# A change to a kernel

A Trainium2 kernel in raw Bass. Each change is traced through the code before it is run; then its result is given, and at the end why.

## The inputs

From the reference program:

~~~python
kernel_name = 'mk_xattn_ffn_d2_seqx_r8_35ece4'
~~~

The reference program's inputs, by name, type and shape:

~~~text
x: float32 [16, 128, 128]
ctx_1024: float32 [16, 120, 128]
L0_xattn_Wq: float32 [128, 128]
L0_xattn_bq: float32 [128]
L0_xattn_Wk: float32 [128, 128]
L0_xattn_bk: float32 [128]
L0_xattn_Wv: float32 [128, 128]
L0_xattn_bv: float32 [128]
L0_xattn_Wo: float32 [128, 128]
L0_xattn_bo: float32 [128]
L0_xattn_w1: float32 [64, 3]
L0_xattn_b1: float32 [64]
L0_xattn_w2: float32 [64, 64]
L0_xattn_b2: float32 [64]
L0_xattn_w3: float32 [1, 64]
L0_xattn_b3: float32 [1]
L0_ffn_norm_scale: float32 [128]
L0_ffn_w_router: float32 [8, 128]
L0_ffn_w_up: float32 [8, 512, 128]
L0_ffn_w_down: float32 [8, 128, 256]
L1_xattn_Wq: float32 [8, 128, 128]
L1_xattn_bq: float32 [8, 128]
L1_xattn_Wk: float32 [8, 128, 128]
L1_xattn_bk: float32 [8, 128]
L1_xattn_Wv: float32 [8, 128, 128]
L1_xattn_bv: float32 [8, 128]
L1_xattn_Wc: float32 [128, 1024]
L1_xattn_bc: float32 [128]
L1_ffn_router_w: float32 [128, 8]
L1_ffn_router_b: float32 [8]
L1_ffn_W1: float32 [8, 128, 64]
L1_ffn_b1: float32 [8, 64]
L1_ffn_W2: float32 [8, 64, 128]
L1_ffn_b2: float32 [8, 128]
~~~

## The kernel

This version passes the check below. Parts that the changes do not touch are left out, as marked.

~~~python
import math
from contextlib import ExitStack
import numpy as np
import concourse.bass as bass
from concourse import mybir
F32 = mybir.dt.float32
F32R = mybir.dt.float32r
BF16 = mybir.dt.bfloat16
U32 = mybir.dt.uint32
ALU = mybir.AluOpType
ACT = mybir.ActivationFunctionType
AX_X = mybir.AxisListType.X
P = 128
NB, LQ, LK, D = 16, 128, 120, 128
H0, DK0 = 16, 8
DH0 = 64
# ... lines 17 to 25 left out
X_GROUPS = 4
# ... lines 27 to 59 left out
def software_pipeline(eng, stages, n=NB, peel=4):
    assert all(lag <= peel - 2 for lag, _ in stages) and (n - peel) % 2 == 0
    def step(b, parity):
        for lag, stage in stages:
            if not isinstance(b, int) or 0 <= b - lag < n:
# ... lines 65 to 79 left out
def reused(eng, sem, b, per=1):
    if not isinstance(b, int) or b >= 2:
        eng.wait_ge(sem, (b - 1) * per)
def build(nc, cols, t, out):
    with ExitStack() as ctx:
# ... lines 85 to 92 left out
        psum = ctx.enter_context(nc.psum_tensor("psum", [P, 8, 512], F32))
# ... lines 94 to 101 left out
        x = sb("x", [P, NB, D])
        ctxT = sb("ctxT", [P, NB, LK])
        qT, (vo_hi, vo_lo) = shared("qT", [P, NB, LQ], [("vo_hi", [P, H1, D], F32R), ("vo_lo", [P, H1, D], F32R)])
# ... lines 105 to 107 left out
        v0 = sb("v0", [LK, NB, D])
# ... lines 109 to 121 left out
        w4T = sb("w4T", [P, 4, D])
        upT = sb("upT", [P, NE * UP_TILES, P])
        dnT = sb("dnT", [P, NE * DN_TILES, D])
        routerT = sb("routerT", [P, NE])
        w1f = sb("w1f", [P, 3, DH0])
        w1T = sb("w1T", [3, DH0])
        w2T = sb("w2T", [DH0, DH0])
        w3c = sb("w3c", [DH0, P])
        qk1 = sb("qk1", [P, H1, D])
        vo1 = sb("vo1", [P, H1, D])
# ... lines 132 to 134 left out
        bout1 = sb("bout1", [1, D])
        router1 = sb("router1", [P, NE])
        ew1 = sb("ew1", [P, NE, F1])
        ew2 = sb("ew2", [P, H1_TILES, D])
        b2rows = sb("b2rows", [P, D])
# ... lines 140 to 143 left out
        bo0 = sb("bo0", [1, D])
        bout0 = sb("bout0", [1, D])
        bc1 = sb("bc1", [1, D])
# ... lines 147 to 149 left out
        nat0 = sb("nat0", [P, 5, D])
        wsm = sb("wsm", [P, 3 + DH0 + DH0])
# ... lines 152 to 156 left out
        mean0 = sb("mean0", [P, NB, 2])
        rstd0 = sb("rstd0", [P, NB])
        xn = sb("xn", [P, 2, D])
        xnT = sb("xnT", [P, 2, LQ])
        work, (gm_hi, gm_lo, gT_hi, gT_lo, _, up_lo) = shared("work", [P, 13552], [
            ("gm_hi", [P, SEQS, LQ], F32R), ("gm_lo", [P, SEQS, LQ], F32R), ("gT_hi", [P, P], F32R),
            ("gT_lo", [P, P], F32R), ("work_head", [P, 9456 - 2 * SEQS * LQ - 2 * P], F32),
            ("up_lo", [P, NE * UP_TILES, P], F32R)])
# ... lines 165 to 167 left out
        upN = area(W_UP, 4096).rearrange("p (t d) -> p t d", d=D)
# ... lines 169 to 172 left out
        wa, (_, up_hi, _, rows_r, _) = shared("wa", [P, 8688], [
            ("wa_head", [P, 3328], F32), ("up_hi", [P, NE * UP_TILES, P], F32R), ("wa_rows", [P, H1_TILES * P], F32),
            ("rows_r", [P, H1_TILES, P], F32R), ("wa_rest", [P, 8688 - 3328 - 4096 - 2 * H1_TILES * P], F32)])
        kexp = wa[:, 0:3840].rearrange("p (z h k) -> p z h k", z=2, h=H0)
        prob = wa[:, 3840:7680].rearrange("p (z h k) -> p z h k", z=2, h=H0)
        craw = wa[0:LK, 7680:7936].rearrange("p (z d) -> p z d", z=2)
        xc = wa[:, 7936:8432].rearrange("p (z c) -> p z c", z=2)
        qs = wa[:, 8432:8688].rearrange("p (z q) -> p z q", z=2)
        mrow = wa[:, 0:H0 * LQ].bitcast(BF16).rearrange("p (z c) -> p z c", z=2)
        vpad = wa[0:LK, 2048:3328].rearrange("p (z g c) -> p z g c", z=2, g=4)
# ... lines 183 to 201 left out
        h1 = wa[:, 0:1024].rearrange("p (z c) -> p z c", z=2)
        b2blk = wa[:, 1024:1536].rearrange("p (s d) -> p s d", s=SEQS)
        yacc = wa[:, 1536:2048].rearrange("p (s d) -> p s d", s=SEQS)
        hg = area(2048, 2048).rearrange("p (m c) -> p m c", m=H1_TILES)
        expert_rows = wa[:, 7424:7936].rearrange("p (m c) -> p m c", m=H1_TILES)
# ... lines 207 to 222 left out
        ld_x = [sem(f"ld_x{g}") for g in range(X_GROUPS)]
        consts_set = sem("consts_set")
        w0_ps, w0_sb = sem("w0_ps"), sem("w0_sb")
        wt_ps, wt_act, wt_dve = sem("wt_ps"), sem("wt_act"), sem("wt_dve")
        f_dve, f_pe, mlp_pe, mlp_act, temp_dve, l1_pe, l1_dve = (
            sem(n) for n in ("f_dve", "f_pe", "mlp_pe", "mlp_act", "temp_dve", "l1_pe", "l1_dve"))
        ln0_st, ln0_ag, ln0_eps, ln0_r = sem("ln0_st"), sem("ln0_ag"), sem("ln0_eps"), sem("ln0_r")
# ... lines 230 to 253 left out
        def _(sp):
            first = [
# ... lines 256 to 264 left out
                (wsm[0:DH0, 0:3], t["L0_xattn_w1"]),
                (wsm[0:DH0, 3:3 + DH0], t["L0_xattn_w2"]),
                (wsm[0:1, 3 + DH0:3 + 2 * DH0], t["L0_xattn_w3"]),
# ... lines 268 to 277 left out
            small_loads = [
                (b1c[0:DH0], t["L0_xattn_b1"].rearrange("(p c) -> p c", c=1)),
                (b2c[0:DH0], t["L0_xattn_b2"].rearrange("(p c) -> p c", c=1)),
# ... lines 281 to 350 left out
        WC_GROUPS = range(12, 14)
        N_GROUPS = 18
        RING_W = 4
        ACT_GROUPS = 9
        def weight_copies(ns, eng, groups):
            for g in groups:
                eng.wait_ge(wt_ps, g + 1)
                src = psum[:, g % RING_W, :].rearrange("p (i d) -> p i d", d=D)
                if g < ACT_GROUPS:
                    ns.copy(weight_groups()[g][0], src).then_inc(wt_act, 1)
                else:
                    ns.tensor_copy(weight_groups()[g][0], src).then_inc(wt_dve, 1)
        def group_copied(eng, g):
            if g < ACT_GROUPS:
                eng.wait_ge(wt_act, g + 1)
            else:
                eng.wait_ge(wt_dve, g - ACT_GROUPS + 1)
# ... lines 368 to 372 left out
        def _(act):
            for g in range(X_GROUPS):
                act.dma_start(x[:, 4 * g:4 * g + 4, :], t["x"][4 * g:4 * g + 4].rearrange("b t d -> t b d")
                              ).then_inc(ld_x[g], 16)
# ... lines 377 to 390 left out
            def a_values(b, z):
                act.wait_ge(a_qkv, b + 1)
                nc.scalar.copy(v0[:, b, :], psum[0:LK, 2, 0:D]).then_inc(a_v, 1)
# ... lines 394 to 407 left out
            weight_copies(nc.scalar, act, range(ACT_GROUPS))
            act.wait_ge(ld_w, 16 * N_W)
            act.wait_ge(mlp_pe, 1)
            nc.scalar.activation(small[0:DH0, 6, :], psum[0:DH0, 4, 0:BH], ACT.Gelu, bias=b1c[0:DH0]
                                 ).then_inc(mlp_act, 1)
            act.wait_ge(mlp_pe, 2)
            nc.scalar.activation(small[0:DH0, 7, :], psum[0:DH0, 5, 0:BH], ACT.Gelu, bias=b2c[0:DH0]
# ... lines 415 to 446 left out
            act.wait_ge(wt_dve, N_GROUPS - ACT_GROUPS)
# ... lines 448 to 451 left out
            def c_slot(g, e):
# ... lines 453 to 456 left out
                if isinstance(g, int) and g == 0:
# ... lines 458 to 488 left out
            def e_slot(g, m):
                v = g * H1_TILES + m
                act.wait_ge(e_h, v + 1)
                if not isinstance(v, int) or v >= 2:
# ... lines 493 to 497 left out
        def _(pool):
# ... lines 499 to 507 left out
            for g in range(X_GROUPS):
                of = slice(4 * g, 4 * g + 4)
                pool.wait_ge(ln0_ag, g + 1)
                nc.gpsimd.tensor_scalar(rstd0[:, of], mean0[:, of, 1], LN_EPS, None, ALU.add).then_inc(ln0_eps, 1)
# ... lines 512 to 523 left out
                nc.gpsimd.tensor_copy(rowneg[:, bass.ds(b * H0, H0)], negmax[:, z, :]).then_inc(a_nkeep, 1)
            def a_expand(b, z):
                pool.wait_ge(a_k, b + 1)
                reused(pool, a_s, b, 2)
                nc.gpsimd.tensor_tensor(kexp[:, z], kT[:, b, :].unsqueeze(1).to_broadcast([P, H0, LK]),
                                        headscale.unsqueeze(2).to_broadcast([P, H0, LK]), ALU.mult
                                        ).then_inc(a_kexp, 1)
            software_pipeline(pool, [(1, a_keep_context), (1, a_expand), (1, a_keep), (3, a_keep_max)], peel=6)
            def tail_rstd(ph):
                s, per = tails[ph], 6 if ph == "b" else 2
                def run(b, z):
                    pool.wait_ge(s["ag"], b + 1)
                    reused(pool, s["xr" if ph == "b" else "xn"], b)
                    r = [rstd[:, z, i:i + 1] for i in range(4)]
                    var = mv[:, z, 1:2]
                    nc.gpsimd.tensor_tensor(r[0], var, eps[:, 1:2], ALU.add).then_inc(s["pool"], 1)
                    pool.wait_ge(s["pool"], b * per + 1)
                    nc.gpsimd.tensor_tensor(r[1], r[0], half_power, ALU.pow).then_inc(s["pool"], 1)
                    if ph == "b":
                        pool.wait_ge(s["pool"], b * per + 2)
                        nc.gpsimd.tensor_tensor(r[2], r[1], r[1], ALU.mult).then_inc(s["pool"], 1)
                        pool.wait_ge(s["pool"], b * per + 3)
                        nc.gpsimd.tensor_tensor(r[0], r[2], var, ALU.mult).then_inc(s["pool"], 1)
                        pool.wait_ge(s["pool"], b * per + 4)
                        nc.gpsimd.tensor_tensor(r[2], r[0], eps[:, 2:3], ALU.add).then_inc(s["pool"], 1)
                        pool.wait_ge(s["pool"], b * per + 5)
                        nc.gpsimd.tensor_tensor(r[3], r[2], half_power, ALU.pow).then_inc(s["pool"], 1)
                return run
            def tail_keep(ph):
                s = tails[ph]
                def run(b, z):
                    pool.wait_ge(s["ev"], b + 1)
                    if ph != "c":
                        nc.gpsimd.tensor_copy(x_hi[:, b, :], xnT[:, z, :]).then_inc(x_rounded[ph], 1)
                        pool.wait_ge(x_rounded[ph], b + 1)
                        nc.gpsimd.tensor_tensor(x_lo[:, b, :], xnT[:, z, :], x_hi[:, b, :].bitcast(F32), ALU.subtract
                                                ).then_inc(s["keep"], 1)
                    else:
                        nc.gpsimd.tensor_copy(xT[:, b, :], xnT[:, z, :]).then_inc(s["keep"], 1)
                return run
            def b_stage(b, z):
                reused(pool, b_s, b, 2)
                nc.gpsimd.tensor_copy(ktS[:, z, :], kT[:, b, :]).then_inc(b_kt, 1)
                reused(pool, b_od, b)
                nc.gpsimd.tensor_copy(
                    vpad[:, z].rearrange("p g (i c) -> p g i c", c=40)[:, :, :, 0:DK0],
                    v0[:, b, :].rearrange("p (g i j) -> p g i j", g=4, j=DK0)).then_inc(b_v, 1)
            pool.wait_ge(a_s, 2 * NB)
            pool.wait_ge(a_bn, 2 * NB)
            pool.wait_ge(a_xc, NB)
            nc.gpsimd.memset(wa[:, 0:H0 * LQ], 0.0).then_inc(mrow_zero, 1)
            nc.gpsimd.memset(vpad[:, :, :, :], 0.0).then_inc(consts_set, 1)
            pool.wait_ge(consts_set, 6)
            pool.wait_ge(l1_pe, 2)
            def b_split(b, z):
                tiles = bass.ds(b * 2, 2)
                pool.wait_ge(b_hi, b + 1)
                nc.gpsimd.tensor_tensor(up_lo[:, tiles, :], upT[:, tiles, :], up_hi[:, tiles, :].bitcast(F32), ALU.subtract
                                        ).then_inc(b_lo, 1)
            software_pipeline(pool, [(0, b_stage), (3, tail_rstd("b")), (2, b_split), (5, tail_keep("b"))], peel=8)
            def c_tails(g):
                for stage, sq in ((tail_rstd, 0), (tail_rstd, 1), (tail_rstd, 2), (tail_keep, 0), (tail_rstd, 3),
                                  (tail_keep, 1), (tail_keep, 2), (tail_keep, 3)):
                    stage("c")(g * SEQS + sq, sq % 2)
            c_tails(0)
            pool.wait_ge(rounded, 3)
            nc.gpsimd.tensor_tensor(vo_lo[:, :, :], vo1[:, :, :], vo_hi[:, :, :].bitcast(F32), ALU.subtract
                                    ).then_inc(halved, 1)
            nc.gpsimd.tensor_tensor(w1_lo[:, :], ew1.rearrange("p n f -> p (n f)"), w1_hi[:, :].bitcast(F32), ALU.subtract
                                    ).then_inc(halved, 1)
            with pool.Fori(1, GROUPS) as g:
                c_tails(g)
            def d_stage(b, z):
                reused(pool, d_vwp, b)
                nc.gpsimd.tensor_copy(c_hi[:, z, :], ctxT[:, b, :]).then_inc(d_chi, 1)
                nc.gpsimd.tensor_copy(cS[:, z, :], ctxT[:, b, :]).then_inc(d_chi, 1)
                pool.wait_ge(d_chi, b * 2 + 2)
                nc.gpsimd.tensor_tensor(c_lo[:, z, :], cS[:, z, :], c_hi[:, z, :].bitcast(F32), ALU.subtract
                                        ).then_inc(d_cs, 1)
            software_pipeline(pool, [(2, d_stage), (4, tail_rstd("d")), (6, tail_keep("d"))], peel=8)
# ... lines 604 to 609 stand in the diff
            nc.vector.tensor_copy(w1T[:, :], psum[0:3, 4, 8:8 + DH0]).then_inc(w0_sb, 1)
# ... lines 611 to 630 stand in the diff
                n = len(carriers)
                carriers.append(sem(f"carried{n}"))
                def stats_wait(b, *waits):
                    for s, v in waits + ((carriers[n], b),):
                        if not isinstance(v, int) or v > 0:
                            dve.wait_ge(s, v)
# ... lines 637 to 642 stand in the diff
                nc.vector.tensor_scalar(xn[:, z, :], x[:, b, :], mean0[:, b, 0:1], rstd0[:, bass.ds(b, 1)],
                                        ALU.subtract, ALU.mult).then_inc(a_xn, 1)
            def a_rowmax(half):
                def run(b, z):
                    dve.wait_ge(a_s, b * 2 + half + 1)
                    if half == 0:
                        reused(dve, a_exp, b, 2)
                        reused(dve, a_nkeep, b)
                    nc.vector.tensor_reduce(
                        negmax[:, z, half * HALF0:(half + 1) * HALF0].rearrange("p (a h) -> p a h", a=2),
                        psum[:, 3 + 2 * half:5 + 2 * half, 0:4 * LK].rearrange("p a (h k) -> p a h k", k=LK),
                        AX_X, ALU.max, negate=True).then_inc(a_neg, 1)
                return run
            def a_stats(half):
                stats_wait = carrier()
                def run(b, z):
                    stats_wait(b, (a_exp, b * 2 + half + 1))
                    for h in range(half * HALF0, (half + 1) * HALF0):
                        s = nc.vector.bn_stats(bnout[:, bass.ds(b * H0 + h, 1), :].rearrange("p a s -> p (a s)"),
                                               prob[:, z, h, :])
                    s.then_inc(a_bn, 1)
                return run
            software_pipeline(dve, [(0, a_norm), (4, a_stats(0)), (3, a_rowmax(0)), (4, a_stats(1)), (3, a_rowmax(1))], peel=6)
            dve.wait_ge(a_nkeep, NB)
            dve.wait_ge(a_k, NB)
            dve.wait_ge(a_bn, 2 * NB)
            mean_e, m2_e, mean_o, m2_o = (bnout[:, :, i] for i in (1, 2, 4, 5))
            HALF_KEYS = LK // 2
            nc.vector.tensor_tensor(small[:, 0, :], mean_e, mean_o, ALU.add)
            nc.vector.tensor_tensor(small[:, 1, :], mean_e, mean_o, ALU.subtract)
            nc.vector.tensor_tensor(small[:, 5, 0:NB], qsum[:, :], ksum[:, :], ALU.mult).then_inc(f_dve, 1)
            dve.wait_ge(f_dve, 1)
            nc.vector.tensor_tensor(small[:, 2, :], small[:, 0, :], small[:, 0, :], ALU.mult)
            nc.vector.tensor_tensor(small[:, 3, :], small[:, 1, :], small[:, 1, :], ALU.mult)
            nc.vector.tensor_tensor(small[:, 4, :].rearrange("p (b h) -> p b h", b=NB),
                                    small[:, 5, 0:NB].unsqueeze(2).to_broadcast([P, NB, H0]),
                                    headmask.unsqueeze(1).to_broadcast([P, NB, H0]), ALU.mult).then_inc(f_dve, 1)
            dve.wait_ge(f_dve, 2)
            nc.vector.scalar_tensor_tensor(out=small[:, 1, :], in0=small[:, 3, :], scalar=HALF_KEYS / 2.0, in1=m2_e,
                                           op0=ALU.mult, op1=ALU.add)
            nc.vector.reciprocal(small[:, 0, :], small[:, 2, :]).then_inc(f_dve, 1)
            dve.wait_ge(f_dve, 3)
            nc.vector.tensor_tensor(small[:, 3, :], small[:, 1, :], m2_o, ALU.add).then_inc(f_dve, 1)
            dve.wait_ge(f_dve, 4)
            nc.vector.scalar_tensor_tensor(out=small[:, 2, :], in0=small[:, 3, :],
                                           scalar=1.0 / ((LK - 1) * HALF_KEYS ** 2), in1=small[:, 0, :],
                                           op0=ALU.mult, op1=ALU.mult).then_inc(f_dve, 1)
            dve.wait_ge(ld_w, 16 * N_W)
            nc.vector.tensor_tensor(bqk[:, :], bqk1[:, 0], bqk1[:, 1], ALU.mult).then_inc(l1_dve, 1)
            weight_copies(nc.vector, dve, range(ACT_GROUPS, N_GROUPS - 3))
            dve.wait_ge(mlp_pe, 3)
            nc.vector.tensor_scalar(small[:, 0, :], psum[:, 4, 256:512], b3c, LOG_T_MIN, ALU.add, ALU.max
                                    ).then_inc(temp_dve, 1)
# ... lines 696 to 702 stand in the diff
            nc.vector.tensor_tensor(small[:, 3, :].rearrange("p (b h) -> p b h", b=NB),
                                    invt.rearrange("p (b h) -> p b h", b=NB),
                                    headmask.unsqueeze(1).to_broadcast([P, NB, H0]), ALU.mult).then_inc(temp_dve, 1)
            dve.wait_ge(temp_dve, 4)
            nc.vector.tensor_reduce(invtT[:, :], small[:, 3, :].rearrange("p (b h) -> p b h", b=NB), AX_X, ALU.add
                                    ).then_inc(temp_dve, 1)
            dve.wait_ge(mlp_pe, 4)
            turned = psum[:, 5, 0:BH].rearrange("p (a q) -> p a q", a=2)
            nc.vector.tensor_copy(mparts[:, :, 0, :], turned).then_inc(temp_dve, 1)
# ... lines 712 to 717 stand in the diff
            nc.vector.tensor_copy(ubias[:, :], psum[:, 6, 2 * H1:3 * H1]).then_inc(l1_dve, 1)
            nc.vector.tensor_copy(bout1[:, :], psum[0:1, 6, 256:256 + D]).then_inc(l1_dve, 1)
            def b_scale(b, z):
                reused(dve, b_qexp, b, 2)
                nc.vector.tensor_scalar(qsc[:, z, :], qT[:, b, :], invtT[:, bass.ds(b, 1)], None, ALU.mult
                                        ).then_inc(b_qsc, 1)
            def b_expand(half):
                def run(b, z):
                    dve.wait_ge(b_qsc, b + 1)
                    reused(dve, b_s, b, 2)
                    heads = slice(half * HALF0, (half + 1) * HALF0)
                    nc.vector.tensor_tensor(qexp[:, z, heads, :],
                                            qsc[:, z, :].unsqueeze(1).to_broadcast([P, HALF0, LQ]),
                                            headmask[:, heads].unsqueeze(2).to_broadcast([P, HALF0, LQ]), ALU.mult
                                            ).then_inc(b_qexp, 1)
                return run
            def b_recip(b, z):
                dve.wait_ge(b_od, b + 1)
                reused(dve, b_oT, b)
                nc.vector.reciprocal(rden[:, z, :], psum[:, 4, LQ:2 * LQ]).then_inc(b_rden, 1)
            def b_norm(b, z):
                dve.wait_ge(b_rden, b + 1)
                reused(dve, b_y, b)
                nc.vector.tensor_tensor(oT[:, z, :], psum[:, 4, 0:LQ], rden[:, z, :], ALU.mult).then_inc(b_oT, 1)
            def b_residual(b, z):
                dve.wait_ge(b_y, b + 1)
                nc.vector.tensor_tensor(x[:, b, :], psum[:, 5, 0:D], x[:, b, :], ALU.add).then_inc(b_x1, 1)
            def tail_stats(ph, ready):
                s, stats_wait = tails[ph], carrier()
                def run(b, z, count=None):
                    stats_wait(b, (ready, b + 1 if count is None else count), (s["ag"], b - 1))
                    nc.vector.bn_stats(bn6[:, z, :], x[:, b, :]).then_inc(s["bn"], 1)
                return run
            def tail_aggr(ph):
                s, stats_wait, pool_per = tails[ph], carrier(), 6 if ph == "b" else 2
                def run(b, z):
                    stats_wait(b, (s["bn"], b + 1), (s["pool"], (b - 1) * pool_per), (s["xn"], b - 1))
                    nc.vector.bn_aggr(mv[:, z, :], bn6[:, z, :]).then_inc(s["ag"], 1)
                return run
            def tail_norm(ph):
                s, pool_per = tails[ph], 6 if ph == "b" else 2
                def run(b, z):
                    dve.wait_ge(s["pool"], (b + 1) * pool_per)
                    reused(dve, s["tp"], b)
                    if ph == "b":
                        reused(dve, s["xr"], b)
                    i = nc.vector.tensor_scalar(xn[:, z, :], x[:, b, :], mv[:, z, 0:1], rstd[:, z, 1:2],
                                                ALU.subtract, ALU.mult)
                    i.then_inc(s["xn"], 1)
                return run
            def tail_rms(b, z):
                s = tails["b"]
                dve.wait_ge(s["xn"], b + 1)
                nc.vector.tensor_scalar(xr[:, z, :], xn[:, z, :], rstd[:, z, 3:4], None, ALU.mult).then_inc(s["xr"], 1)
                nc.vector.tensor_tensor(x[:, b, :], x[:, b, :], xn[:, z, :], ALU.add).then_inc(b_x, 1)
            software_pipeline(dve, [(0, b_scale), (4, tail_norm("b")), (0, b_expand(0)), (4, tail_rms),
                                    (3, b_residual), (0, b_expand(1)), (3, tail_stats("b", b_x1)), (2, b_recip),
                                    (3, tail_aggr("b")), (2, b_norm)], peel=8)
            def route(n, logits, bias):
                at = n * R_COUNT
                count = [at]
                def done(ins):
                    count[0] += 1
                    ins.then_inc(r_dve, 1)
                def after_all():
                    dve.wait_ge(r_dve, count[0])
                if bias is None:
                    done(nc.vector.tensor_copy(lg[:, :, :], logits))
                else:
                    done(nc.vector.tensor_tensor(lg[:, :, :], logits, bias.unsqueeze(1).to_broadcast([P, NB, NE]),
                                                 ALU.add))
                after_all()
                for b in range(NB):
                    i = nc.vector.max(mx8[:, b, :], lg[:, b, :])
                done(i)
                after_all()
                for b in range(NB):
                    i = nc.vector.max_index(ix8[:, b, :], mx8[:, b, :], lg[:, b, :])
                done(i)
                done(nc.vector.tensor_tensor(rt[:, 0, :], mx8[:, :, 1], mx8[:, :, 0], ALU.subtract))
# ... lines 798 to 821 left out
            def c_hidden(g, e):
                u = g * NE + e
                for j in range(DN_TILES):
# ... lines 825 to 827 left out
                    if not isinstance(u, int) or u >= 2:
# ... lines 829 to 831 left out
            def c_accumulate(g, e):
# ... lines 833 to 836 left out
                for sq in range(SEQS):
                    b = g * SEQS + sq
                    i = nc.vector.scalar_tensor_tensor(out=x[:, b, :], in0=psum[:, 4 + e % 2, sq * D:(sq + 1) * D],
# ... lines 840 to 850 left out
            def c_slot(g, e):
                c_hidden(g, e)
                if isinstance(g, int) and g == 0 and e == ROUTE_SLOT:
# ... lines 854 to 856 left out
                elif not isinstance(g, int) or g:
                    c_accumulate(g - 1, NE - 1)
                if not isinstance(g, int) or g:
# ... lines 860 to 900 left out
            def d_residual(b, z):
                dve.wait_ge(d_y, b + 1)
                nc.vector.tensor_tensor(x[:, b, :], psum[:, BANK_TAIL, 128:128 + D], x[:, b, :], ALU.add
# ... lines 904 to 923 left out
            def e_mask(g):
                if not isinstance(g, int) or g:
# ... lines 926 to 931 left out
            def e_residual(g):
                dve.wait_ge(e_y, g + 1)
                if not isinstance(g, int) or g:
# ... lines 935 to 938 left out
            def e_slot(g, m):
                v = g * H1_TILES + m
                if m == 0:
                    e_mask(g)
                    if not isinstance(g, int) or g:
# ... lines 944 to 951 left out
        def _(pe):
            def turn(dst, src, k):
                return nc.tensor.transpose(dst, src, ident[0:k, 0:k])
            pe.wait_ge(ld_first, 16 * N_FIRST)
            for i in range(4):
                m = turn(psum[:, 0, i * D:(i + 1) * D], nat0[:, i, :], P)
            m.then_inc(w0_ps, 1)
            pe.wait_ge(consts_set, 5)
            turn(psum[:, 4, 0:NE], nat0[0:NE, 4, :], NE)
            turn(psum[0:3, 4, 8:8 + DH0], wsm[0:DH0, 0:3], DH0)
            turn(psum[0:DH0, 4, 128:128 + DH0], wsm[0:DH0, 3:3 + DH0], DH0)
            nc.tensor.matmul(psum[0:DH0, 4, 256:256 + P], wsm[0:1, 3 + DH0:3 + 2 * DH0], ones[0:1, :],
                             start=True, stop=True).then_inc(w0_ps, 1)
            pe.wait_ge(w0_sb, 2)
            for c in range(3):
                nc.tensor.matmul(psum[:, 5, c * DH0:(c + 1) * DH0], sel[0:3, c, :], w1T[:, :], start=True, stop=True)
            nc.tensor.matmul(psum[0:1, 5, 256:256 + D], bv0, w4T[:, 3, :], start=True, stop=False)
            nc.tensor.matmul(psum[0:1, 5, 256:256 + D], ones[0:1, 0:1], bo0[:, :], start=False, stop=True
                             ).then_inc(w0_ps, 1)
            def a_turn(b, z):
                pe.wait_ge(a_xn, b + 1)
                pe.wait_ge(ld_ctx[z], (b - z + 2) * 8)
                if not isinstance(b, int) or b >= 1:
                    pe.wait_ge(a_xc, b)
                turn(psum[:, 0, 0:LQ], xn[:, z, :], P)
                turn(psum[:, 0, LQ:LQ + LK], craw[:, z, :], LK).then_inc(a_tps, 1)
            def a_project(b, z):
                pe.wait_ge(a_xc, b + 1)
                if not isinstance(b, int) or b >= 1:
                    pe.wait_ge(a_k, b)
                    pe.wait_ge(a_v, b)
                nc.tensor.matmul(psum[:, 1, 0:LQ], w4T[:, 0, :], xc[:, z, 0:LQ], start=True, stop=True)
                nc.tensor.matmul(psum[:, 1, LQ:LQ + LK], w4T[:, 1, :], xc[:, z, LQ:LQ + LK], start=True, stop=True)
                nc.tensor.matmul(psum[0:LK, 2, 0:D], xc[:, z, LQ:LQ + LK], w4T[:, 2, :], start=True, stop=True
                                 ).then_inc(a_qkv, 1)
            def a_scores(half):
                def run(b, z):
                    pe.wait_ge(a_q, b + 1)
                    pe.wait_ge(a_kexp, b + 1)
                    if not isinstance(b, int) or b >= 1:
                        pe.wait_ge(a_exp, b * 2 + half - 1)
                    for j in range(2):
                        h = half * HALF0 + 4 * j
                        m = nc.tensor.matmul(psum[:, 3 + 2 * half + j, 0:4 * LK], qs[:, z, :],
                                             kexp[:, z, h:h + 4, :].rearrange("p h k -> p (h k)"), start=True, stop=True)
                    m.then_inc(a_s, 1)
                return run
            software_pipeline(pe, [(3, a_scores(0)), (1, a_turn), (3, a_scores(1)), (1, a_project)], peel=6)
            pe.wait_ge(ld_w, 16 * N_W)
            small1 = keep[:, 384:384 + 2 * H1]
            for h in range(H1):
                nc.tensor.matmul(small1[:, h:h + 1], l1N[:, 1, h, :], bqk1[:, 0, h:h + 1], start=True, stop=True)
                m = nc.tensor.matmul(small1[:, H1 + h:H1 + h + 1], l1N[:, 0, h, :], bqk1[:, 1, h:h + 1],
                                     start=True, stop=True)
            m.then_inc(l1_pe, 1)
            pe.wait_ge(a_exp, 2 * NB)
            pe.wait_ge(a_xc, NB)
            pe.wait_ge(a_k, NB)
            pe.wait_ge(a_v, NB)
            def weights(groups):
                for g in groups:
                    if g >= RING_W:
                        group_copied(pe, g - RING_W)
                    if g == WC_GROUPS[-1] + 3:
                        group_copied(pe, WC_GROUPS[-1])
                    for i, ops in enumerate(weight_groups()[g][1]):
                        dst = psum[:, g % RING_W, i * D:(i + 1) * D]
                        m = turn(dst, ops[1], P) if ops[0] == "turn" else \
                            nc.tensor.matmul(dst, ops[1], ops[2], start=True, stop=True)
                    m.then_inc(wt_ps, 1)
            weights(range(ACT_GROUPS))
            pe.wait_ge(f_dve, 5)
            for c, feature in enumerate((small[:, 4, :], rowneg[:, :], small[:, 2, :])):
                m = nc.tensor.matmul(psum[0:DH0, 4, 0:BH], w1f[:, c, :], feature, start=(c == 0), stop=(c == 2))
            m.then_inc(mlp_pe, 1)
            weights(range(ACT_GROUPS, ACT_GROUPS + 3))
            pe.wait_ge(mlp_act, 1)
            nc.tensor.matmul(psum[0:DH0, 5, 0:BH], w2T[:, :], small[0:DH0, 6, :], start=True, stop=True
                             ).then_inc(mlp_pe, 1)
            weights(range(ACT_GROUPS + 3, N_GROUPS - 3))
# ... lines 1032 to 1039 stand in the diff
                m = nc.tensor.matmul(psum[0:1, 6, 256:256 + D], bqk1[:, 2, h:h + 1], wcT[:, h, :],
                                     start=False, stop=(h == H1 - 1))
            m.then_inc(l1_pe, 1)
            pe.wait_ge(temp_dve, T_SCALED)
# ... lines 1044 to 1049 stand in the diff
                    pe.wait_ge(s["xr" if ph == "b" else "xn"], b + 1)
                    if not isinstance(b, int) or b >= 1:
                        pe.wait_ge(s["ev"], b)
                    if ph == "d":
                        pe.wait_ge(d_x, min(b + 2, NB) if isinstance(b, int) else b + 2)
                    turn(tail_ps, (xr if ph == "b" else xn)[:, z, :], P).then_inc(s["tp"], 1)
                return run
            def tail_logits(ph, dst, weights):
                s = tails[ph]
                def run(b, z):
                    pe.wait_ge(s["ev"], b + 1)
                    nc.tensor.matmul(dst[:, b, :], xnT[:, z, :], weights, start=True, stop=True).then_inc(s["lg"], 1)
                return run
            def b_scores(half):
                def run(b, z):
                    pe.wait_ge(b_qexp, b * 2 + half + 1)
                    pe.wait_ge(b_kt, b + 1)
                    if not isinstance(b, int) or b >= 1:
                        pe.wait_ge(b_exp, b * 2 + half - 1)
                    for j in range(2):
                        h = half * HALF0 + 4 * j
                        nc.tensor.matmul(psum[0:LK, 2 * half + j, :], ktS[:, z, :],
                                         qexp[:, z, h:h + 4, :].rearrange("p h q -> p (h q)"), start=True, stop=False)
                    pe.wait_ge(ld_m[z], (b - z + 2) * 8)
                    for j in range(2):
                        h, dst = half * HALF0 + 4 * j, psum[0:LK, 2 * half + j, :]
                        m = nc.tensor.matmul(dst, onesb[:, :], mrow[:, z, h * LQ:(h + 4) * LQ], start=False, stop=True)
                    m.then_inc(b_s, 1)
                return run
            def b_output(b, z):
                pe.wait_ge(b_exp, b * 2 + 2)
                pe.wait_ge(b_v, b + 1)
                if not isinstance(b, int) or b >= 1:
                    pe.wait_ge(b_oT, b)
                for c, pad in ((0, None), (1, opad)):
                    for g in range(4):
                        for i in range(4):
                            w = vpad[:, z, g, 32 * i:32 * i + 32] if pad is None else pad[:, 32 * i:32 * i + 32]
                            m = nc.tensor.matmul(psum[32 * g:32 * g + 32, 4, c * LQ:(c + 1) * LQ], w,
                                                 probT[:, z, 4 * g + i, :], start=(i == 0), stop=(i == 3))
                m.then_inc(b_od, 1)
            def b_project(b, z):
                pe.wait_ge(b_oT, b + 1)
                if not isinstance(b, int) or b >= 1:
                    pe.wait_ge(b_x1, b)
                nc.tensor.matmul(psum[:, 5, 0:D], oT[:, z, :], w4T[:, 3, :], start=True, stop=False)
                nc.tensor.matmul(psum[:, 5, 0:D], ones[0:1, :], bout0[:, :], start=False, stop=True).then_inc(b_y, 1)
            pe.wait_ge(temp_dve, T_PARTS)
            software_pipeline(pe, [(5, tail_turn("b")), (1, b_scores(0)), (3, b_project), (2, b_output),
                                   (5, tail_logits("b", logits0, routerT)), (1, b_scores(1))], peel=8)
            def c_up_project(g, e):
                columns = lambda a: a[:, bass.ds(g * SEQS, SEQS), :].rearrange("p b q -> p (b q)")
                for j in range(DN_TILES):
                    v = (g * NE + e) * DN_TILES + j
                    if not isinstance(v, int) or v >= DN_TILES:
                        pe.wait_ge(c_h, v - 1)
                    for bank, tile, done in ((2 * j + 1, DN_TILES + j, c_gate), (2 * j, j, c_up)):
                        w = e * UP_TILES + tile
                        nc.tensor.matmul(psum[:, bank, :], up_hi[:, w, :], columns(x_hi), start=True, stop=False)
                        nc.tensor.matmul(psum[:, bank, :], up_hi[:, w, :], columns(x_lo), start=False, stop=False)
                        nc.tensor.matmul(psum[:, bank, :], up_lo[:, w, :], columns(x_hi), start=False, stop=True
                                         ).then_inc(done, 1)
            def c_down_project(g, e):
                u = g * NE + e
                pe.wait_ge(c_h, (u + 1) * DN_TILES)
                if not isinstance(u, int) or u >= 2:
                    pe.wait_ge(c_acc, u - 1)
                for sq in range(SEQS):
                    for j in range(DN_TILES):
                        m = nc.tensor.matmul(psum[:, 4 + e % 2, sq * D:(sq + 1) * D],
                                             hT[:, e % 2, j, sq * LQ:(sq + 1) * LQ], dnT[:, e * DN_TILES + j, :],
                                             start=(j == 0), stop=(j == DN_TILES - 1))
                m.then_inc(c_dn, 1)
            c_turn, c_logits = tail_turn("c"), tail_logits("c", u1, uvec)
            def c_slot(g, e):
                tails_too = not isinstance(g, int) or g > 0
                c_up_project(g, e)
                if e:
                    c_down_project(g, e - 1)
                elif tails_too:
# ... lines 1130 to 1141 left out
            def d_queries(b, z):
                if not isinstance(b, int) or b >= 1:
# ... lines 1144 to 1148 left out
            def d_scores(b, z):
                pe.wait_ge(d_q2, b + 1)
                if not isinstance(b, int) or b >= 1:
# ... lines 1152 to 1156 left out
            def d_values(b, z):
                pe.wait_ge(d_cs, b + 1)
                if not isinstance(b, int) or b >= 1:
# ... lines 1160 to 1173 left out
            def d_output(b, z):
                pe.wait_ge(d_aT, b + 1)
                pe.wait_ge(d_vw, b + 1)
                if not isinstance(b, int) or b >= 1:
                    pe.wait_ge(d_x, b)
                reused(pe, tails["d"]["ev"], b)
                dst = psum[:, BANK_TAIL, 128:128 + D]
# ... lines 1181 to 1190 left out
            def e_hidden(g, m):
                v = g * H1_TILES + m
                if not isinstance(v, int) or v >= 2:
# ... lines 1194 to 1199 left out
            def e_gates(g, m):
                v = g * H1_TILES + m
                pe.wait_ge(e_gm, g + 1)
                if not isinstance(v, int) or v >= 2:
# ... lines 1204 to 1208 left out
            def e_output(g):
                pe.wait_ge(e_b2, g + 1)
                pe.wait_ge(e_hg, (g + 1) * H1_TILES)
                if not isinstance(g, int) or g:
                    pe.wait_ge(e_acc, g)
                for sq in range(SEQS):
                    dst = psum[:, 4, sq * D:(sq + 1) * D]
# ... lines 1216 to 1224 left out
            def e_slot(g, m):
                if not isinstance(g, int) or g or m >= 2:
                    e_hidden(g, m)
                if m == 0 and (not isinstance(g, int) or g):
# ... lines 1229 to 1237 left out
def kernel(**inputs):
# ... lines 1239 to 1249 left out
    out = nc.dram_tensor("out_0_dram", (NB, LQ, D), F32, kind="ExternalOutput").ap()
# ... lines 1251 to 1253 left out
~~~

## The check

Each version is built for the chip and then run in the instruction-level simulator with its race detector on. The run must end, and the outputs must be finite and agree with the reference within bounds. A version can fail by a data race, a semaphore race, a deadlock, NaN or inf, wrong values, a read of memory that it has not written, or a refusal by the build. The simulator fills memory that was never written with NaN and refuses most reads of bytes that still belong to an earlier tile. The race detector takes semaphore waits and drains, with what follows from them, as order. Queue order serves between TensorE's matmuls and transposes, except in the row-tile case below; on another engine it does not order a compute instruction's write after an earlier compute instruction's read, whatever the distance. It also counts as data races, when nothing orders them, two engines on one PSUM bank and 32-partition quadrant, reads included; two matmuls from different row tiles of one tiling mode into one bank and quadrant; and two Pool instructions in which different Q7 cores both read or both write the same 16 partitions, the cores being counted from each operand's start partition. A wait on an engine's compute instruction covers its earlier compute instructions. Most reads of SBUF or PSUM bytes last written under another tensor's name are refused, padding included.

## Change 1, to the kernel above

~~~diff
--- before.py
+++ after.py
@@ -604,6 +604,16 @@
         @block.vector
         def _(dve):
             nc.vector.memset(ones[:, :], 1.0).then_inc(consts_set, 1)
+            bn0 = wa[:, 0:NB * 6].rearrange("p (b s) -> p b s", b=NB)
+            for g in range(X_GROUPS):
+                dve.wait_ge(ld_x[g], 16)
+                for b in range(4 * g, 4 * g + 4):
+                    i = nc.vector.bn_stats(bn0[:, b, :], x[:, b, :])
+                i.then_inc(ln0_st, 1)
+                dve.wait_ge(ln0_st, g + 1)
+                for b in range(4 * g, 4 * g + 4):
+                    i = nc.vector.bn_aggr(mean0[:, b, :], bn0[:, b, :])
+                i.then_inc(ln0_ag, 1)
             dve.wait_ge(w0_ps, 1)
             nc.vector.tensor_copy(w4T[:, :, :], psum[:, 0, :].rearrange("p (i d) -> p i d", i=4)).then_inc(w0_sb, 1)
             dve.wait_ge(w0_ps, 2)
@@ -611,20 +621,6 @@
             nc.vector.tensor_copy(w2T[:, :], psum[0:DH0, 4, 128:128 + DH0]).then_inc(w0_sb, 1)
             nc.vector.tensor_copy(w3c[:, :], psum[0:DH0, 4, 256:256 + P]).then_inc(w0_sb, 1)
             nc.vector.tensor_copy(routerT[:, :], psum[:, 4, 0:NE]).then_inc(w0_sb, 1)
-            bn0 = wa[:, 0:NB * 6].rearrange("p (b s) -> p b s", b=NB)
-            for g in range(X_GROUPS):
-                dve.wait_ge(ld_x[g], 16)
-                for b in range(4 * g, 4 * g + 4):
-                    i = nc.vector.bn_stats(bn0[:, b, :], x[:, b, :])
-                i.then_inc(ln0_st, 1)
-                if g == 1:
-                    dve.wait_ge(w0_ps, 3)
-                    nc.vector.tensor_copy(w1f.rearrange("p c h -> p (c h)"), psum[:, 5, 0:3 * DH0]).then_inc(w0_sb, 1)
-                    nc.vector.tensor_copy(bout0[:, :], psum[0:1, 5, 256:256 + D]).then_inc(w0_sb, 1)
-                dve.wait_ge(ln0_st, g + 1)
-                for b in range(4 * g, 4 * g + 4):
-                    i = nc.vector.bn_aggr(mean0[:, b, :], bn0[:, b, :])
-                i.then_inc(ln0_ag, 1)
             dve.wait_ge(ln0_r, 1)
             carriers = []
             def carrier():
@@ -637,6 +633,10 @@
                     nc.vector.memset(carried[:, n:n + 1], 0.0).then_inc(carriers[n], 1)
                 return stats_wait
             def a_norm(b, z):
+                if isinstance(b, int) and b == 1:
+                    dve.wait_ge(w0_ps, 3)
+                    nc.vector.tensor_copy(w1f.rearrange("p c h -> p (c h)"), psum[:, 5, 0:3 * DH0]).then_inc(w0_sb, 1)
+                    nc.vector.tensor_copy(bout0[:, :], psum[0:1, 5, 256:256 + D]).then_inc(w0_sb, 1)
                 reused(dve, a_tps, b)
                 if isinstance(b, int) and b % 4 == 0 and b < 4 * X_GROUPS:
                     dve.wait_ge(ln0_r, b // 4 + 1 if b == 0 else X_GROUPS)
@@ -696,7 +696,6 @@
             dve.wait_ge(temp_dve, 1)
             nc.vector.tensor_scalar(small[:, 1, :], small[:, 0, :], LOG_T_MAX, math.log(2.0), ALU.min, ALU.add
                                     ).then_inc(temp_dve, 1)
-            weight_copies(nc.vector, dve, range(N_GROUPS - 3, N_GROUPS))
             dve.wait_ge(mlp_act, 3)
             nc.vector.scalar_tensor_tensor(out=small[:, 2, :], in0=rowneg[:, :], scalar=math.sqrt(DK0),
                                            in1=invt[:, :], op0=ALU.mult, op1=ALU.mult).then_inc(temp_dve, 1)
@@ -712,6 +711,7 @@
             dve.wait_ge(temp_dve, 6)
             nc.vector.tensor_tensor(mparts[:, :, 1, :], turned, mparts[:, :, 0, :], ALU.subtract
                                     ).then_inc(temp_dve, 1)
+            weight_copies(nc.vector, dve, range(N_GROUPS - 3, N_GROUPS))
             dve.wait_ge(l1_pe, 2)
             nc.vector.tensor_copy(cvec[:, :], keep[:, 384:384 + H1]).then_inc(l1_dve, 1)
             nc.vector.tensor_copy(uvec[:, :], keep[:, 384 + H1:384 + 2 * H1]).then_inc(l1_dve, 1)
@@ -1032,8 +1032,8 @@
             pe.wait_ge(mlp_act, 2)
             nc.tensor.matmul(psum[:, 4, 256:512], w3c[:, :], small[0:DH0, 7, :], start=True, stop=True
                              ).then_inc(mlp_pe, 1)
-            weights(range(N_GROUPS - 3, N_GROUPS))
             pe.wait_ge(l1_dve, 1)
+            group_copied(pe, WC_GROUPS[-1])
             nc.tensor.matmul(psum[:, 6, 2 * H1:3 * H1], ones[:, :], bqk[:, :], start=True, stop=True)
             nc.tensor.matmul(psum[0:1, 6, 256:256 + D], ones[0:1, 0:1], bc1[:, :], start=True, stop=False)
             for h in range(H1):
@@ -1044,6 +1044,7 @@
             for half in range(2):
                 m = turn(psum[:, 5, half * P:(half + 1) * P], small[:, 2, half * P:(half + 1) * P], P)
             m.then_inc(mlp_pe, 1)
+            weights(range(N_GROUPS - 3, N_GROUPS))
             def tail_turn(ph):
                 s = tails[ph]
                 def run(b, z):
~~~

### Trace

1. Hunks in order.
- DVE: the LN0 statistics loop (`bn0` = wa[:,0:96], `mean0`, `ld_x`, `ln0_st`, `ln0_ag`) moves ahead of the five w0 copies.
- DVE: the old loop goes, with its g==1 copies of `w1f` and `bout0` from bank 5.
- `a_norm`: those two copies now run at b==1, after `w0_ps` >= 3.
- DVE: `weight_copies` 15..17 leaves its place after the second `temp_dve` increment and lands after the second `mparts` write.
- PE: `weights` 15..17 moves from before the bank 6 bias matmuls to after the two bank 5 turns. `group_copied(pe, 13)` is added.

2. Does the earlier statistics loop break anything? It needs only `ld_x[g]`, which comes from ACT DMAs. `bn_aggr` follows `ln0_st >= g+1`. Pool overwrites wa[0:96] through `kexp` only after `a_k`, which descends from `a_xn`, and a wait on `a_xn` covers earlier DVE work. `ln0_r` separates `mean0` from its use as a scalar.

3. Can `w0_sb` and `w0_ps` deadlock? DVE gives 1..5 before `a_norm`. PE needs 2, then posts `w0_ps` 3. At b==1 DVE waits for that value with no compute of ACT in front. The increments reach 7 as before. b=1 is a Python integer in the peeled prologue: dynamic trips need b minus a lag of up to 4 to be at least 2.

4. Can PE overwrite bank 5 before the late copies? `a_scores(1)` for b=0 writes banks 5 and 6 at step 3. PE has passed `a_turn(1)` at step 2, which waits `a_xn >= 2`. That increment is on `a_norm(1)`, after both copies. ACT reads bank 5 only after `a_s`. `w1f` is read after `f_dve` 5. Ordered.

5. PE after `mlp_pe` 3: `group_copied(pe, 13)` waits `wt_dve >= 5`. DVE copied groups 9..14 (values 1..6) before its wait on `mlp_pe` 3, so there is no cycle, and `wcT` from groups 12 and 13 is complete. Bank 6 was freed by `a_exp` 2*NB.

6. Moved ring groups: 15 uses bank 3 and waits for group 11 (`wt_dve` 3); 16 uses bank 0 and waits for 12; 17 uses bank 1 and waits for 13. DVE copies 15..17 before `b_scale`, so `wt_dve` ends at 9. `b_scores` writes banks 0..3 after `b_qexp`, which follows those copies. `temp_dve` keeps its sequence, and the turns need no group from 15 on. The banks and the semaphore cycle close.

7. Which waits used to imply that groups 15..17 had finished? `l1_pe` 2 did: its matmul followed `weights(15..17)` on PE. Now it fires before them. Pool does `pool.wait_ge(l1_pe, 2)` and then `b_stage`. For b=0 and b=1, `reused` gives no wait, so `nc.gpsimd.tensor_copy(ktS[:, z, :], ...)` runs at once for both slots.

8. Do the other Pool writes stay ordered? `b_split(0)` runs at step 2 after `b_stage(2)`, which waits `b_s >= 2`. That implies PE past group 17 and `b_qexp`, hence the DVE copies. `vo_lo` waits `rounded` 3, in a later phase. The `vpad` and `mrow` memsets already preceded the `l1_pe` wait. Only the first two `ktS` writes hang on `l1_pe` 2 alone.

9. What would that wait protect? `ktS` is declared in left-out lines. The visible layout overlays `work` heavily, with `upN` among its views. If the wait was for `wcT`, or for natural tiles such as `l1N`, PE still reads them afterwards: `if g == WC_GROUPS[-1] + 3` shows that group 16 consumes group 13's output. DVE's later copies do not hold Pool back. Pool could then write slots 0 and 1 during groups 15..17. The overlay itself cannot be confirmed from printed lines.

10. Similar exposure: the `mparts` writes, and so T_PARTS, now precede DVE's copies of groups 15..17. The place of `mparts` is left out too. `qexp` and `probT` come after the DVE copies or `b_s`, so they are safe.

11. Weighing: the bank 5 move, ring order and counts close. The weakened `l1_pe` 2 is the open place. As `b_stage` is the first Pool work behind it, and `ktS` its only write without another PE-derived wait, the wait probably existed to guard reused bytes. The likeliest failure is Pool's write of `ktS` unordered against PE reads in groups 15..17. Should the bytes prove disjoint, the version would pass.

Verdict before the run: it fails with a data race (chance of passing: 48 in 100).

### Result

The version passed the check.

## Why change 1 passed

A near version failed with a data race:

~~~text
RaceCondition: Single-core race (core 0)
WRITE(work) without proper synchronization with prior op READ(work) which is PE instruction #241, but this WRITE is only synchronized with PE instructions through #229.
Prior Instruction I-4896 :  PE Matmult out=[dt.float32@psum_set+3328:[[4096, 1], [1, 128]]] in=[dt.float32@work_set+12288:[[13552, 128], [1, 128]], dt.float32@bqk1_set+16:[[24, 128], [1, 1]]] start_tensor_calc=False stop_tensor_calc=False tile_size=(128, 32) tile_position=(0, 0) 
Current Instruction I-2645 : DVE TensorCopy wait:S[wt_ps]>=13 out=[dt.float32@work_set+12288:[[13552, 128], [1, 512]]] in=[dt.float32@psum_set:[[4096, 128], [1, 512]]]  update:S[wt_dve]++1
~~~

From that version to this one:

~~~diff
--- before.py
+++ after.py
@@ -1034,4 +1034,5 @@
                              ).then_inc(mlp_pe, 1)
             pe.wait_ge(l1_dve, 1)
+            group_copied(pe, WC_GROUPS[-1])
             nc.tensor.matmul(psum[:, 6, 2 * H1:3 * H1], ones[:, :], bqk[:, :], start=True, stop=True)
             nc.tensor.matmul(psum[0:1, 6, 256:256 + D], ones[0:1, 0:1], bc1[:, :], start=True, stop=False)
~~~

The easiest place to break is the PE bias matmul that reads `wcT`. In the passing kernel `weights(range(N_GROUPS - 3, N_GROUPS))` ran before it. There `group_copied(pe, g - RING_W)` and the extra wait at g = 16 made PE wait for the copies of groups 12 and 13. The change moves that call behind the matmuls.

What remains does not cover those copies. `weights` for groups 12 to 14 waits only up to group 10, and `pe.wait_ge(l1_dve, 1)` is met by the `bqk` product, before DVE copies any weight group. The added `group_copied(pe, WC_GROUPS[-1])` is `wt_dve` >= 5, which covers groups 9 to 13.

The near version lacks only that line. Its message pairs the PE matmul at psum+3328 (bank 6, column 256), reading work+12288 with `bqk1` at 16, with the DVE copy that waits `wt_ps` >= 13, which is group 12. The read had run before the write that should feed it. The rule, that across engines the consumer must be ordered behind the producer's write, fits the message, which finds the write without proper synchronization with the read; the Trainium skill's overview says that engines synchronise only through semaphores.

No cycle arises: DVE makes these copies before it waits on `mlp_pe` 3. The bank 5 copies, now later in `a_norm(1)`, stand before its `a_xn` increment, which `a_turn(1)` awaits.

On a chip. No chip run of this version is shown, and a pass in the simulator leaves that open.

The trace in hindsight. Step 5 reached the deciding line, and steps 2 to 4 and 6 recount correctly. Step 7 shows rightly that `pool.wait_ge(l1_pe, 2)` no longer implies groups 15 to 17. Steps 8, 9 and 11 went wrong: 8 miscounts the writes behind that wait, and 9 and 11 lean on the guess that it had guarded bytes which those groups read. Step 9 admits that the overlay "cannot be confirmed from printed lines", yet step 11 makes it the likeliest failure.

The printed code allows another reading: the increment sits on the last of the bias matmuls that read `wcT`, and the wait still covers these. What the wait was written for is not shown. Nothing printed placed `ktS` or `mparts` over a source of the moved groups, so the forecast should have rested on the closed steps.

Step 9 also takes the g = 16 wait as proof that the group reads group 13's output, though `weight_groups` is not shown. Step 8 says that only the first two `ktS` writes hang on `l1_pe` 2 alone, and step 11 calls `ktS` the "only write" without another PE-derived wait, but the `vpad` copy has none either for b = 0 and 1; the earlier `vpad` memset already writes those bytes.

To carry over. When a block is moved past a consumer, list every wait inside the block that the consumer relied on and check that one of at least that value now stands before it. A weakened wait makes no data race by itself: a conflicting access has to exist, such as one to the same bytes or, between two engines, to one PSUM bank and quadrant, so look for that access before forecasting one.
